# A change to a kernel

A Trainium2 kernel in raw Bass. Each change is traced through the code before it is run; then its result is given, and at the end why.

## The kernel

This version passes the check below. Parts that the changes do not touch are left out, as marked.

~~~python
from contextlib import ExitStack
import concourse.bass as bass
from concourse import mybir
F32 = mybir.dt.float32
F32R = mybir.dt.float32r
BF16 = mybir.dt.bfloat16
I32 = mybir.dt.int32
ALU = mybir.AluOpType
ACT = mybir.ActivationFunctionType
AX = mybir.AxisListType
P = 128
LN_EPS = 1e-5
# ... lines 13 to 21 left out
class FfnSems:
    def __init__(self, sem, tag):
# ... lines 24 to 28 left out
        self.xn2_done = sem(tag + "xn2_done")
        self.xnT_done = sem(tag + "xnT_done")
        self.xf_done = sem(tag + "xf_done")
        self.xhi_done = sem(tag + "xhi_done")
# ... lines 33 to 38 stand in the diff
        self.scw_done = sem(tag + "scw_done")
        self.scwT_done = sem(tag + "scwT_done")
        self.wT_done = sem(tag + "wT_done")
        self.w_stored = sem(tag + "w_stored")
# ... lines 43 to 51 left out
class AttentionSems:
    def __init__(self, sem):
# ... lines 54 to 62 left out
        self.qlo_done = sem("a_qlo_done")
        self.sc_done = sem("a_sc_done")
        self.max_done = sem("a_max_done")
        self.exp_done = sem("a_exp_done")
        self.tp_done = sem("a_tp_done")
        self.pT_done = sem("a_pT_done")
# ... lines 69 to 72 left out
        self.fin_done = sem("a_fin_done")
def macaron_kernel(nc, x, Qw, Kw, Vw, Wg, bias_corr, W1, W2, Ws1, Ws2, out):
    B, S, D = x.shape
    E, I, _ = W1.shape
    NT = B * S // P
    TG = 4
    GT = TG * P
    NG = NT // TG
    F = E * I + Ws1.shape[0]
    NCH = F // P
    NC = E * I // P
    QT = S // P
    EG = E // N_GRP
    UN = 2
    AHEAD = 4
# ... lines 88 to 90 left out
    PREP = 4
# ... lines 92 to 96 left out
    scratch = nc.dram_tensor("scratch", [2, NG, E, GT], F32, kind="Internal").ap()
    with ExitStack() as ctx:
        def sb(name, shape, dt=F32):
            return ctx.enter_context(nc.sbuf_tensor(name, shape, dt))
        def sem(name):
            return ctx.enter_context(nc.semaphore(name))
# ... lines 103 to 113 left out
        wgT = sb("wgT", [P, E])
# ... lines 115 to 135 left out
        x_f = sb("x_f", [P, UN, GT])
        x_hi = sb("x_hi", [P, UN, GT], F32R)
        x_lo = sb("x_lo", [P, UN, GT], F32R)
        scores = sb("scores", [P, UN, TG, E])
# ... lines 140 to 181 left out
        HQ = QT // 2
# ... lines 183 to 185 left out
        psum = ctx.enter_context(nc.psum_tensor("psum", [P, 8, 512], F32))
        up_ps = [psum[:, b, :] for b in range(HB)]
        o_ps = [psum[:, 3, :], psum[:, 4, :]]
        tr_ps = psum[:, 5, :]
        lg_ps = psum[:, 6, :]
        wT_ps = psum[:, 7, :]
        sc_ps = [psum[:, 0:2, :].rearrange("p a n -> p (a n)"), psum[:, 2:4, :].rearrange("p a n -> p (a n)")]
        tp_ps = psum[:, 4:6, :].rearrange("p a n -> p (a n)")
        misc_ps = psum[:, 6, :]
# ... lines 195 to 206 left out
        FF = [FfnSems(sem, "f0_"), FfnSems(sem, "f1_")]
        AT = AttentionSems(sem)
        def wait(eng, s, value):
            if not (isinstance(value, int) and value <= 0):
                eng.wait_ge(s, value)
        def nothing(step):
# ... lines 213 to 215 left out
        def _(sp):
# ... lines 217 to 221 left out
            sp.dma_start(bias_bc[:], bias_corr.rearrange("(a e) -> a e", a=1).broadcast_to([P, E])).then_inc(bias_in, 16)
# ... lines 223 to 228 left out
            def ffn(phase):
                F = FF[phase]
                def spread(n, u):
                    sp.wait_ge(F.wT_done, n + 1)
# ... lines 233 to 235 left out
                    if phase == 1 and isinstance(n, int) and n < UN:
                        if n == 0:
                            sp.wait_ge(FF[0].s_done, NG * NCH)
                        else:
                            sp.wait_ge(AT.u_done, 2 * B)
                    if not (isinstance(n, int) and n < 2):
                        sp.wait_ge(F.s_done, NCH * (n - 1) + 1)
                    for e in range(P // I):
                        src = scratch[phase, bass.ds(n, 1)].rearrange("n (c e) t -> (n e) c t", e=P // I)[e:e + 1]
                        sp.dma_start(wb[e * I:(e + 1) * I, u], src.broadcast_to([I, NC, GT])).then_inc(F.w_loaded, 16)
# ... lines 246 to 262 left out
            sp.wait_ge(stored, 16 * NG)
        @block.gpsimd
        def _(pool):
# ... lines 266 to 277 left out
            def inv_std(S_, n, var, out_, readers):
                pool.wait_ge(S_.var_done, n + 1)
                for r, count in readers:
                    wait(pool, r, count)
# ... lines 282 to 284 left out
            def ffn(F):
                def norm_root(g):
                    pool.wait_ge(F.wsum_done, g + 1)
                    wait(pool, F.scw_done, g)
# ... lines 289 to 314 left out
                def body(i, last):
                    for u in range(UN):
                        g = i * UN + u
                        for c in range(NCH):
                            j = u * NCH + c
                            if c == 0 and not last:
                                inv(g + PREP)
                            if c == 1 and not last:
                                norm_root(g + 2)
                            if c == 6 and not last:
                                x_lo_part(g + 2, u)
                            if last and F is FF[0] and j == 4:
                                attention_inv(0)
                            if not (last and j + AHEAD >= UN * NCH):
                                lo_part(i * (UN * NCH) + j + AHEAD, (j + AHEAD) % (UN * NCH))
# ... lines 330 to 339 left out
        def _(sc):
# ... lines 341 to 346 left out
            def normalise(F, g, t):
                if t == 0:
                    sc.wait_ge(F.shift_done, g + 1)
                    wait(sc, F.xnT_done, g)
                ins = nc.scalar.activation(xn[:, t, :], x_sb[:, bass.ds(g * TG + t, 1), :].rearrange("p t d -> p (t d)"),
                                           ACT.Identity, bias=shift[:, t:t + 1], scale=rstd[:, t:t + 1])
                if t == TG // 2 - 1:
                    ins.then_inc(F.xn_done, 1)
            def ffn(F, phase):
                def x_copy(g, u, src):
                    sc.wait_ge(F.xnT_done, g + 1)
                    wait(sc, F.xlo_done, g - 1)
                    wait(sc, F.lg_done, g - 1)
                    copy(x_f[:, u, :], src).then_inc(F.xf_done, 1)
                def x_hi_copy(g, u):
                    sc.wait_ge(F.xf_done, g + 1)
                    wait(sc, F.up_done, NCH * (g - 1))
# ... lines 364 to 374 stand in the diff
                    copy(wT[:], src[0:E, :]).then_inc(F.wT_done, 1)
                def oT_copy(g, u):
                    sc.wait_ge(F.down_done, NCH * (g + 1))
                    wait(sc, F.oTr_done, g)
                    copy(oT[:], o_ps[u]).then_inc(F.oT_copied, 1)
                def square(m, j):
                    sc.wait_ge(F.s_done, m + 1)
                    wait(sc, F.down_done, m + 1 - RING)
# ... lines 383 to 387 left out
                        normalise(F, n, t)
                def opening():
                    first_half(0)
# ... lines 391 to 403 stand in the diff
                    first_half(2)
# ... lines 405 to 427 stand in the diff
                    for u in range(UN):
                        g = i * UN + u
                        for c in range(NCH):
                            j = u * NCH + c
# ... lines 432 to 438 stand in the diff
                                x_hi_copy(g + 2, u)
                            if c == 7 and not last:
                                wT_copy(g + 2, wT_ps)
                            if c == 8 and not last:
                                x_copy(g + PREP, u, tr_ps)
# ... lines 444 to 454 stand in the diff
            def attention(close_ffn, start_ffn, lead_ffn):
                A = AT
                def z_hi_copy(b, u, half, src):
                    sc.wait_ge(A.t_done, 2 * b + half + 1)
                    copy(z_hi[:, u, half * 512:half * 512 + 512], src).then_inc(A.zhi_done, 1)
                def q_hi_copy(b, u, half, src):
                    sc.wait_ge(A.q_done, 2 * b + half + 1)
                    copy(q_hi[u][:, half * 512:half * 512 + 512], src).then_inc(A.qhi_done, 1)
                def uT_copy(b, half):
                    sc.wait_ge(A.u_done, 2 * b + half + 1)
                    wait(sc, A.out_done, 2 * (b - 1) + half + 1)
                    copy(uT[:, half, :], u_ps).then_inc(A.uT_done, 1)
                def exp(b, t, u):
                    m = QT * b + t
                    sc.wait_ge(A.max_done, m + 1)
                    wait(sc, A.tp_done, m + 1 - PR)
                    w = (t + 1) * P
                    nc.scalar.activation(prob[:, t % PR, 0:w], sc_ps[t % 2][:, 0:w], ACT.Exp, bias=nmax[:, u, t:t + 1],
                                         accum_out=rsum[:, u, t:t + 1]).then_inc(A.exp_done, 1)
                def pT_copy(b, t):
# ... lines 475 to 477 left out
                    if t % HQ == 0:
                        wait(sc, A.u_done, 2 * (b - 1) + half + 1)
                    copy(pT[half][:, 0:t + 1, q0:q0 + P],
                         tp_ps[:, 0:(t + 1) * P].rearrange("p (k q) -> p k q", q=P)).then_inc(A.pT_done, 1)
                def begin(k):
# ... lines 483 to 488 left out
                def body(i, first, last):
                    for u in range(UN):
                        b = i * UN + u
                        old = not (first and u == 0)
                        new = not (last and u == UN - 1)
                        for t in range(QT):
                            if t == 0 and not old:
                                close_ffn()
                            if t >= 2:
                                pT_copy(b, t - 2)
                            elif old:
                                pT_copy(b - 1, QT + t - 2)
                            if t == 7 and new:
                                q_hi_copy(b + 1, 1 - u, 0, misc_ps)
                            exp(b, t, u)
                            if t == 3:
                                q_hi_copy(b, u, 1, q_ps)
                            if t == 3 and old:
                                uT_copy(b - 1, 1)
                            if t == 0 and old:
                                uT_copy(b - 1, 0)
                            if t == 1 and old:
                                z_hi_copy(b, u, 1, z_ps)
                            if t == 5 and new:
                                z_hi_copy(b + 1, 1 - u, 0, misc_ps)
                            if last:
                                start_ffn(u * QT + t)
                def run():
                    body(0, True, False)
# ... lines 518 to 525 stand in the diff
                        lead_ffn(c)
                    uT_copy(B - 1, 1)
                    lead_ffn(AHEAD - 1)
                return begin, run
            def weights_hi(w):
                sc.wait_ge(wt_done, w + 1)
                src = wt_ps[w]
                flat = lambda a, k: a[:, 4 * k:4 * k + 4, :].rearrange("p c n -> p (c n)")
                if w < 2:
                    copy(flat(w1_hi, w), src).then_inc(wt_hi, 1)
                elif w < 4:
# ... lines 537 to 539 left out
                    copy(flat(w2_hi, w - 2), src).then_inc(wt_hi, 1)
                else:
                    copy(w1_hi[:, NC, :], src[:, 0:P])
                    copy(w2_hi[:, NC, :], src[:, P:2 * P])
                    copy(qkT[:].rearrange("p c n -> p (c n)"), src[:, 2 * P:4 * P]).then_inc(wt_hi, 1)
            def attention_matrix():
                copy(identb[:], ident[:]).then_inc(m_copied, 1)
                sc.wait_ge(m_done, 1)
                copy(m_f[:], wT_ps[:, 0:P], scale=float(D) ** -0.5).then_inc(m_copied, 1)
                sc.wait_ge(m_copied, 2)
                copy(m_hi[:], m_f[:]).then_inc(m_hi_done, 1)
            sc.wait_ge(const_done, 5)
            opening0, _, lead0, run0, close0 = ffn(FF[0], 0)
            _, start1, lead1, run1, close1 = ffn(FF[1], 1)
            opening0()
# ... lines 555 to 563 stand in the diff
            tt = nc.vector.tensor_tensor
            f32 = lambda ap: ap.bitcast(F32)
            v.wait_ge(const_done, 5)
            nc.vector.memset(cand[:, :, E:E + 4], ABSENT).then_inc(FF[0].stat, 1)
# ... lines 568 to 570 left out
            def weights_lo(w):
                v.wait_ge(wt_hi, w + 1)
                src = wt_ps[w]
                flat = lambda a, k: a[:, 4 * k:4 * k + 4, :].rearrange("p c n -> p (c n)")
                if w < 2:
                    tt(flat(w1_lo, w), src, f32(flat(w1_hi, w)), ALU.subtract).then_inc(wt_lo, 1)
                elif w < 4:
                    tt(flat(w2_lo, w - 2), src, f32(flat(w2_hi, w - 2)), ALU.subtract).then_inc(wt_lo, 1)
                else:
                    tt(w1_lo[:, NC, :], src[:, 0:P], f32(w1_hi[:, NC, :]), ALU.subtract)
                    tt(w2_lo[:, NC, :], src[:, P:2 * P], f32(w2_hi[:, NC, :]), ALU.subtract).then_inc(wt_lo, 1)
# ... lines 582 to 591 left out
            def norm_eps(S_, n, mv_, tiles, base):
                v.wait_ge(S_.stat, base + (n + 1) * (2 * tiles))
                nc.vector.tensor_scalar(mv_[:, 0:tiles, 1], mv_[:, 0:tiles, 1], LN_EPS, None, ALU.add).then_inc(S_.var_done, 1)
            def ffn(F, phase):
# ... lines 596 to 598 left out
                def norm_shift(g):
                    v.wait_ge(F.rstd_done, g + 1)
                    wait(v, F.xn_done, g)
                    wait(v, F.xn2_done, g)
# ... lines 603 to 606 left out
                def mean(g):
                    wait(v, F.shift_done, g)
                    norm_mean(F, g, bn, mv, TG, base)
                    norm_eps(F, g, mv, TG, base)
                def normalise(g, t):
                    v.wait_ge(F.shift_done, g + 1)
                    wait(v, F.xnT_done, g)
                    ins = nc.vector.tensor_scalar(xn[:, t, :], x_sb[:, bass.ds(g * TG + t, 1), :].rearrange("p t d -> p (t d)"),
                                                  rstd[:, t:t + 1], shift[:, t:t + 1], ALU.mult, ALU.add)
                    if t == TG - 1:
                        ins.then_inc(F.xn2_done, 1)
                def route(g, u, part):
                    done = [sum(STEPS[:part])]
                    score = scores[:, u]
                    def do(ins):
                        ins.then_inc(F.route, 1)
# ... lines 623 to 625 left out
                    def newton(part_):
                        if part_ == 0:
                            do(nc.vector.scalar_tensor_tensor(inv_u[:], inv[:], -0.5, score, ALU.mult, ALU.mult))
                        if part_ == 1:
                            do(tt(inv_w[:], inv_u[:], inv[:], ALU.mult))
                        if part_ == 2:
# ... lines 632 to 637 stand in the diff
                                                   ALU.mult, ALU.add))
                    if part == 1:
                        ch = choice[:].rearrange("p t (g e) -> p (t g) e", e=EG)
                        after(1)
# ... lines 642 to 703 left out
                    if part == 7:
# ... lines 705 to 708 left out
                        wait(v, F.scw_done, g)
                        do(nc.vector.scalar_tensor_tensor(chosen_root[:], marked[:, :, 0:E], PICKED, root[:], ALU.is_ge, ALU.mult))
                    if part == 8:
# ... lines 712 to 714 left out
                        nc.vector.tensor_scalar(wsum[:], wsum[:], ROUTE_EPS, 1.0 / ROUTE_SCALE,
                                                ALU.add, ALU.mult).then_inc(F.wsum_done, 1)
                    if part == 9:
                        v.wait_ge(F.norm_done, g + 1)
                        wait(v, F.scwT_done, g)
# ... lines 720 to 722 left out
                def gate(g, c, m, j, u):
# ... lines 724 to 726 left out
                    wait(v, F.sq_done, m + 1 - RING)
                    s_, h_ = s_sb[:, j % RING, :], up_ps[j % HB]
                    if c < NC:
                        ins = nc.vector.scalar_tensor_tensor(s_, h_, 0.0, wb[:, u, c, :], ALU.max, ALU.mult)
                    else:
                        ins = nc.vector.tensor_scalar(s_, h_, 0.0, None, ALU.max)
                    ins.then_inc(F.s_done, 1)
                def residual(g):
                    v.wait_ge(F.oTr_done, g + 1)
                    xs = x_sb[:, bass.ds(g * TG, TG), :].rearrange("p t d -> p (t d)")
                    nc.vector.scalar_tensor_tensor(xs, tr_ps, 0.5, xs, ALU.mult, ALU.add).then_inc(F.res_done, 1)
# ... lines 738 to 741 left out
                def route_parts(n, *parts):
                    for part in parts:
                        route(n, n % UN, part)
                def opening():
# ... lines 746 to 761 left out
                    route_parts(1, 0, 1)
# ... lines 763 to 765 left out
                    weights_lo(4)
                    route_parts(1, 2, 3, 4, 5, 6, 7, 8)
                    v.wait_ge(x_rest, 16)
                    stats(PREP, range(TG))
# ... lines 770 to 788 stand in the diff
                    start(17 + c)
                def body(i, first, last, extra):
                    for u in range(UN):
                        g = i * UN + u
                        for c in range(NCH):
                            j = u * NCH + c
                            m = i * (UN * NCH) + j
                            if j + AHEAD < UN * NCH:
                                gate(g + (c + AHEAD) // NCH, (c + AHEAD) % NCH, m + AHEAD, j + AHEAD, (j + AHEAD) // NCH)
                            elif not last:
                                gate(g + 1, (c + AHEAD) % NCH, m + AHEAD, (j + AHEAD) % (UN * NCH), 0)
                            if not last:
                                if c == 0:
                                    mean(g + PREP)
                                if c == 1:
                                    stats(g + PREP + 1, range(2))
                                if c == 3:
                                    stats(g + PREP + 1, range(2, TG))
                                    norm_shift(g + PREP)
                                if 3 <= c < 3 + TG // 2:
                                    normalise(g + PREP, c - 3 + TG // 2)
                                for part in ((7,), (8,), (), (), (9,), (), (), (), ())[c]:
                                    route(g + 2, u, part)
                                for part in ((), (), (), (0,), (1,), (2,), (3,), (4,), (5, 6))[c]:
                                    route(g + 3, 1 - u, part)
# ... lines 814 to 826 stand in the diff
            def attention(close_ffn, start_ffn, lead_ffn):
                A = AT
                def z_lo_part(b, u, half, src):
                    v.wait_ge(A.zhi_done, 2 * b + half + 1)
                    cs = slice(half * 512, half * 512 + 512)
                    tt(z_lo[:, u, cs], src, f32(z_hi[:, u, cs]), ALU.subtract).then_inc(A.zlo_done, 1)
                def q_lo_part(b, u, half, src):
                    v.wait_ge(A.qhi_done, 2 * b + half + 1)
                    cs = slice(half * 512, half * 512 + 512)
                    tt(q_lo[u][:, cs], src, f32(q_hi[u][:, cs]), ALU.subtract).then_inc(A.qlo_done, 1)
# ... lines 837 to 842 left out
                def mean(b):
                    wait(v, A.zn_done, 2 * b)
                    norm_mean(A, b, a_bn, a_mv, QT, 0)
                def normalise(b, u, half):
                    v.wait_ge(A.rstd_done, b + 1)
                    wait(v, A.u_done, 2 * (b - 1))
                    for t in range(half * HQ, (half + 1) * HQ):
                        ins = nc.vector.tensor_scalar(zn[:, u, t, :], x_sb[:, bass.ds(b * QT + t, 1), :].rearrange("p t d -> p (t d)"),
                                                      a_mv[:, t, 0:1], a_rstd[:, t:t + 1], ALU.subtract, ALU.mult)
                    ins.then_inc(A.zn_done, 1)
                def finish(b, u, half):
                    v.wait_ge(A.exp_done, QT * b + (half + 1) * HQ)
                    nc.vector.reciprocal(rinv[:, half, :], rsum[:, u, half * HQ:(half + 1) * HQ]).then_inc(A.rinv_done, 1)
                    v.wait_ge(A.out_done, 2 * b + half + 1)
                    v.wait_ge(A.rinv_done, 2 * b + half + 1)
                    for t in range(HQ):
                        xs = x_sb[:, bass.ds(b * QT + half * HQ + t, 1), :].rearrange("p t d -> p (t d)")
                        ins = nc.vector.scalar_tensor_tensor(xs, misc_ps[:, t * P:(t + 1) * P], rinv[:, half, t:t + 1], xs,
                                                             ALU.mult, ALU.add)
                    ins.then_inc(A.fin_done, 1)
                def begin(k):
# ... lines 864 to 882 left out
                def body(i, first, last):
                    for u in range(UN):
                        b = i * UN + u
                        old = not (first and u == 0)
                        new = not (last and u == UN - 1)
                        for t in range(QT):
                            if t == 5 and old:
                                finish(b - 1, 1 - u, 1)
                            row_max(b, t, u)
                            if t == 0 and not old:
                                close_ffn()
                                v.wait_ge(FF[0].res_done, NG)
                            if t < 2 and new:
                                stats(b + 1, t)
                            if t == 2 and old:
                                z_lo_part(b, u, 1, z_ps)
                                finish(b - 1, 1 - u, 0)
                            if t == 2 and new:
                                mean(b + 1)
                            if t == 3 and new:
                                norm_eps(A, b + 1, a_mv, QT, 0)
                            if t == 3:
                                q_lo_part(b, u, 1, q_ps)
                            if t == 3 and new:
                                normalise(b + 1, 1 - u, 0)
                            if t == 5 and new:
                                z_lo_part(b + 1, 1 - u, 0, misc_ps)
                                normalise(b + 1, 1 - u, 1)
                            if t == 7 and new:
                                q_lo_part(b + 1, 1 - u, 0, misc_ps)
                            if last:
                                start_ffn(u * QT + t)
                def run():
                    body(0, True, False)
                    with v.Fori(1, B // UN - 1) as i:
                        body(i, False, False)
                    body(B // UN - 1, False, True)
# ... lines 920 to 939 stand in the diff
            mm = nc.tensor.matmul
            def split3(out_, l_hi, l_lo, r_hi, r_lo, start=True, stop=True):
                mm(out_, l_hi, r_hi, start=start, stop=False)
                mm(out_, l_hi, r_lo, start=False, stop=False)
                return mm(out_, l_lo, r_hi, start=False, stop=stop)
            def weights_transpose(w):
                dst = wt_ps[w]
# ... lines 947 to 957 left out
                for c, src in enumerate(srcs):
                    ins = nc.tensor.transpose(dst[:, c * P:(c + 1) * P], src, ident[:])
                ins.then_inc(wt_done, 1)
            def attention_matrix():
                pe.wait_ge(wt_hi, N_SETS)
                pe.wait_ge(FF[0].wT_done, UN)
                mm(wT_ps[:, 0:P], qkT[:, 0, :], qkT[:, 1, :], start=True, stop=True).then_inc(m_done, 1)
            def ffn(F, phase):
                def xn_transpose(g, dst):
                    pe.wait_ge(F.xn_done, g + 1)
                    pe.wait_ge(F.xn2_done, g + 1)
# ... lines 969 to 979 stand in the diff
                    wait(pe, F.wT_done, g)
                    for t in range(TG):
                        ins = nc.tensor.transpose(dst[0:E, t * P:(t + 1) * P], scw[:, t, :], ident[:])
                    ins.then_inc(F.scwT_done, 1)
                def up(g, c, m, j, u):
                    if c == 0:
                        pe.wait_ge(F.xlo_done, g + 1)
                    wait(pe, F.s_done, m + 1 - HB)
                    split3(up_ps[j % HB], w1_hi[:, c, :], w1_lo[:, c, :], x_hi[:, u, :], x_lo[:, u, :]).then_inc(F.up_done, 1)
                def down(g, c, m, j, u):
                    if c == 0:
                        wait(pe, F.oT_copied, g - 1)
# ... lines 992 to 999 left out
                def o_transpose(g, copied):
                    pe.wait_ge(F.oT_copied, g + 1)
                    pe.wait_ge(F.xf_done, copied)
                    wait(pe, F.res_done, g)
                    for t in range(TG):
                        ins = nc.tensor.transpose(tr_ps[:, t * P:(t + 1) * P], oT[:, t * P:(t + 1) * P], ident[:])
                    ins.then_inc(F.oTr_done, 1)
                def opening():
                    pe.wait_ge(const_done, 2)
                    pe.wait_ge(wg_in, 16)
# ... lines 1010 to 1028 stand in the diff
                    attention_matrix()
                    pe.wait_ge(wt_hi, N_SETS)
# ... lines 1031 to 1046 stand in the diff
                    up(0, c, c, c, 0)
                def body(i, first, last, extra):
                    for u in range(UN):
                        g = i * UN + u
                        for c in range(NCH):
                            j = u * NCH + c
                            m = i * (UN * NCH) + j
                            if j + AHEAD < UN * NCH:
                                up(g + (c + AHEAD) // NCH, (c + AHEAD) % NCH, m + AHEAD, j + AHEAD, (j + AHEAD) // NCH)
# ... lines 1056 to 1062 stand in the diff
                                w_transpose(g + 2, wT_ps)
                            if c == 7 and not last:
                                wait(pe, F.xf_done, g + PREP)
                                wait(pe, F.res_done, g)
# ... lines 1067 to 1080 stand in the diff
            def attention(close_ffn, start_ffn, lead_ffn):
                A = AT
                N1 = FF[1]
                def z_transpose(b, u, half, dst):
                    pe.wait_ge(A.zn_done, 2 * b + half + 1)
                    for t in range(HQ):
                        ins = nc.tensor.transpose(dst[:, t * P:(t + 1) * P], zn[:, u, half * HQ + t, :], ident[:])
                    ins.then_inc(A.t_done, 1)
                def q_product(b, u, half, dst):
                    pe.wait_ge(A.zlo_done, 2 * b + half + 1)
                    cs = slice(half * 512, half * 512 + 512)
                    split3(dst, m_hi[:], m_lo[:], z_hi[:, u, cs], z_lo[:, u, cs]).then_inc(A.q_done, 1)
                def score(b, t, u):
                    if t % HQ == 0:
                        pe.wait_ge(A.qlo_done, 2 * b + t // HQ + 1)
                    wait(pe, A.exp_done, QT * b + t - 1)
                    dst = sc_ps[t % 2]
                    w = (t + 1) * P
                    qs = slice(t * P, (t + 1) * P)
                    for c0 in range(0, w, 512):
                        c1 = min(c0 + 512, w)
                        ins = split3(dst[:, c0:c1], q_hi[u][:, qs], q_lo[u][:, qs], z_hi[:, u, c0:c1], z_lo[:, u, c0:c1],
                                     stop=(c1 < w))
                    mm(dst[:, t * P:w], identb[:], maskb[:], start=False, stop=True).then_inc(A.sc_done, 1)
                def prob_transpose(b, t):
# ... lines 1106 to 1111 stand in the diff
                def mix(b, u, half, k0, k1):
                    last = (half + 1) * HQ
                    if k0 == 0:
                        pe.wait_ge(A.pT_done, QT * b + last)
                        wait(pe, A.uT_done, 2 * b + half)
                    for k in range(k0, k1):
                        q0 = max(0, k - half * HQ) * P
                        ins = mm(u_ps[:, q0:], zn[:, u, k, :], pT[half][:, k, q0:], start=(k == 0), stop=(k == last - 1))
                    if k1 == last:
# ... lines 1121 to 1133 stand in the diff
                def begin(k):
                    if k == 10:
                        z_transpose(0, 0, 0, misc_ps)
                    if k == 12:
                        z_transpose(0, 0, 1, u_ps)
                    if k == 15:
                        q_product(0, 0, 0, misc_ps)
                def body(i, first, last):
                    for u in range(UN):
# ... lines 1143 to 1145 left out
                        for t in range(QT):
# ... lines 1147 to 1153 left out
                            if t == 2 and not old:
                                pe.wait_ge(FF[0].res_done, NG)
# ... lines 1156 to 1159 left out
                            if t == 1 and old:
                                values(b - 1, 0)
                                pe.wait_ge(A.exp_done, QT * b)
                                z_transpose(b, u, 1, z_ps)
                            if t == 3:
                                pe.wait_ge(A.exp_done, QT * b + 1)
# ... lines 1166 to 1172 left out
                            if t == 5 and new:
                                wait(pe, A.fin_done, 2 * b)
                                z_transpose(b + 1, 1 - u, 0, misc_ps)
                            if t == 7:
                                mix(b, u, 0, 0, HQ)
                            if last:
                                start_ffn(u * QT + t)
                def run():
                    pe.wait_ge(m_ready, 1)
                    body(0, True, False)
                    with pe.Fori(1, B // UN - 1) as i:
                        body(i, False, False)
                    body(B // UN - 1, False, True)
# ... lines 1186 to 1210 stand in the diff
def kernel(**inputs):
    import numpy as _np
    import concourse.bacc as _bacc
    from concourse import mybir as _mybir
# ... lines 1215 to 1226 left out
~~~

## The check

Each version is built for the chip and then run in the instruction-level simulator with its race detector on. The run must end, and the outputs must be finite and agree with the reference within bounds. A version can fail by a data race, a semaphore race, a deadlock, NaN or inf, wrong values, a read of memory that it has not written, or a refusal by the build. The simulator fills memory that was never written with NaN and refuses most reads of bytes that still belong to an earlier tile.

## Change 1, to the kernel above

~~~diff
--- before.py
+++ after.py
@@ -33,6 +33,8 @@
         self.xlo_done = sem(tag + "xlo_done")
         self.lg_done = sem(tag + "lg_done")
         self.sig_done = sem(tag + "sig_done")
+        self.denom_done = sem(tag + "denom_done")
+        self.score_done = sem(tag + "score_done")
         self.route = sem(tag + "route")
         self.wsum_done = sem(tag + "wsum_done")
         self.norm_done = sem(tag + "norm_done")
@@ -364,11 +366,11 @@
                     if phase == 1 and isinstance(g, int) and g < UN:
                         sc.wait_ge(AT.sc_done, QT * (B - 1))
                     copy(x_hi[:, u, :], x_f[:, u, :]).then_inc(F.xhi_done, 1)
-                def sigmoid(g, u):
+                def sigmoid(g, u, src, by_exp=False):
                     sc.wait_ge(F.lg_done, g + 1)
                     wait(sc, F.wsum_done, g - 1)
-                    nc.scalar.activation(scores[:, u].rearrange("p t e -> p (t e)"), lg_ps[:, 0:TG * E],
-                                         ACT.Sigmoid).then_inc(F.sig_done, 1)
+                    nc.scalar.activation(scores[:, u].rearrange("p t e -> p (t e)"), src[:, 0:TG * E],
+                                         ACT.Exp if by_exp else ACT.Sigmoid, scale=-1.0 if by_exp else 1.0).then_inc(F.sig_done, 1)
                 def wT_copy(g, src):
                     sc.wait_ge(F.scwT_done, g + 1)
                     wait(sc, F.w_stored, 16 * g)
@@ -391,13 +393,13 @@
                     sc.wait_ge(wgT_done, 1)
                     copy(wgT[:], lg_ps[:, 0:E]).then_inc(wgT_copied, 1)
                     x_copy(0, 0, tr_ps)
-                    sigmoid(0, 0)
+                    sigmoid(0, 0, lg_ps)
                     first_half(1)
                     x_hi_copy(0, 0)
                     weights_hi(0)
                     weights_hi(1)
                     x_copy(1, 1, tr_ps)
-                    sigmoid(1, 1)
+                    sigmoid(1, 1, lg_ps)
                     weights_hi(2)
                     weights_hi(3)
                     x_hi_copy(1, 1)
@@ -405,23 +407,23 @@
                     x_copy(2, 0, tr_ps)
                     wT_copy(0, wT_ps)
                     weights_hi(4)
-                    sigmoid(2, 0)
+                    sigmoid(2, 0, lg_ps)
                     first_half(3)
                     x_copy(3, 1, tr_ps)
                     wT_copy(1, wT_ps)
                     attention_matrix()
                 def start(k):
                     for n in range(PREP):
-                        if k == (1, 5, 9, 12)[n]:
+                        if k == (1, 3, 9, 11)[n]:
                             first_half(n)
-                        if k == (2, 7, 10, 13)[n]:
-                            x_copy(n, n % UN, misc_ps)
-                        if n < 3 and k == (3, 8, 11)[n]:
-                            sigmoid(n, n % UN)
+                        if k == (2, 4, 10, 12)[n]:
+                            x_copy(n, n % UN, tr_ps)
+                        if n < 3 and k == (3, 5, 11)[n]:
+                            sigmoid(n, n % UN, tr_ps, by_exp=True)
                         if n < 2 and k == (8, 9)[n]:
                             x_hi_copy(n, n)
-                        if n < 2 and k == (14, 16)[n]:
-                            wT_copy(n, (misc_ps, wT_ps)[n])
+                        if n < 2 and k == (13, 16)[n]:
+                            wT_copy(n, (tr_ps, wT_ps)[n])
                 def lead(c):
                     square(c, c)
                 def body(i, first, last, extra):
@@ -432,7 +434,7 @@
                             if c == 0 and not (first and u == 0):
                                 oT_copy(g - 1, 1 - u)
                             if c == 3 and not last:
-                                sigmoid(g + 3, 1 - u)
+                                sigmoid(g + 3, 1 - u, lg_ps)
                             if 4 <= c < 4 + TG // 2 and not last:
                                 normalise(F, g + PREP, c - 4)
                             if c == 6 and not last:
@@ -444,11 +446,11 @@
                             if not (last and j + AHEAD >= UN * NCH):
                                 square(i * (UN * NCH) + j + AHEAD, (j + AHEAD) % (UN * NCH))
                             extra(j)
-                def run(extra):
-                    body(0, True, False, nothing)
+                def run(first_extra, last_extra):
+                    body(0, True, False, first_extra)
                     with sc.Fori(1, NG // UN - 1) as i:
                         body(i, False, False, nothing)
-                    body(NG // UN - 1, False, True, extra)
+                    body(NG // UN - 1, False, True, last_extra)
                 def close():
                     oT_copy(NG - 1, (NG - 1) % UN)
                 return opening, start, lead, run, close
@@ -518,8 +520,8 @@
                     with sc.Fori(1, B // UN - 1) as i:
                         body(i, False, False)
                     body(B // UN - 1, False, True)
+                    uT_copy(B - 1, 0)
                     pT_copy(B - 1, QT - 2)
-                    uT_copy(B - 1, 0)
                     pT_copy(B - 1, QT - 1)
                     start_ffn(16)
                     for c in range(AHEAD - 1):
@@ -555,9 +557,9 @@
             for c in range(AHEAD):
                 lead0(c)
             begin_attention, run_attention = attention(close0, start1, lead1)
-            run0(begin_attention)
+            run0(nothing, begin_attention)
             run_attention()
-            run1(nothing)
+            run1(nothing, nothing)
             close1()
         @block.vector
         def _(v):
@@ -632,6 +634,11 @@
                             do(nc.vector.scalar_tensor_tensor(inv[:], inv_w[:], 1.5, inv[:], ALU.add, ALU.mult))
                     if part == 0:
                         v.wait_ge(F.sig_done, g + 1)
+                        if phase == 1 and isinstance(g, int) and g < 3:
+                            nc.vector.tensor_scalar(score, score, 1.0, None, ALU.add).then_inc(F.denom_done, 1)
+                            v.wait_ge(F.denom_done, g + 1)
+                            nc.vector.reciprocal(score, score).then_inc(F.score_done, 1)
+                            v.wait_ge(F.score_done, g + 1)
                         wait(v, F.wsum_done, g)
                         do(tt(choice[:], score, bias_bc[:].unsqueeze(1).to_broadcast([P, TG, E]), ALU.add))
                         do(nc.vector.tensor_scalar(inv[:].bitcast(I32), score.bitcast(I32), -0.5, float(RSQRT_GUESS),
@@ -770,19 +777,20 @@
                     route_parts(1, 9)
                     v.wait_ge(m_hi_done, 1)
                     tt(m_lo[:], m_f[:], f32(m_hi[:]), ALU.subtract).then_inc(m_ready, 1)
+                    route_parts(2, 0, 1, 2, 3)
                 def start(k):
                     for n in range(PREP + 1):
-                        if k == (0, 2, 8, 11, 15)[n]:
+                        if k == (0, 2, 8, 10, 14)[n]:
                             if n == 0:
                                 v.wait_ge(AT.fin_done, 2 * (B - 3))
                             stats(n, range(TG))
                             if n < PREP:
                                 mean(n)
-                        if n < PREP and k == (1, 3, 9, 12)[n]:
+                        if n < PREP and k == (1, 3, 9, 11)[n]:
                             second_half(n)
-                    for n, slots in ((0, {5: (0, 1), 6: (2, 3), 7: (4, 5), 8: (6,), 9: (7, 8), 11: (9,)}),
-                                     (1, {10: (0, 1), 11: (2, 3), 12: (4,), 13: (5, 6), 14: (7, 8), 16: (9,)}),
-                                     (2, {17: (0, 1), 18: (2, 3), 19: (4, 5), 20: (6,)})):
+                    for n, slots in ((0, {4: (0, 1), 5: (2,), 6: (3,), 7: (4, 5), 8: (6,), 9: (7, 8), 10: (9,)}),
+                                     (1, {10: (0, 1), 11: (2, 3), 12: (4, 5), 13: (6,), 14: (7, 8), 15: (9,)}),
+                                     (2, {15: (0, 1), 16: (2, 3), 17: (4, 5), 18: (6,)})):
                         route_parts(n, *slots.get(k, ()))
                 def lead(c):
                     gate(0, c, c, c, 0)
@@ -814,13 +822,13 @@
                             if c == 2 and not (first and u == 0):
                                 residual(g - 1)
                             extra(j)
-                def run(extra):
+                def run(first_extra, last_extra):
+                    body(0, True, False, first_extra)
                     if phase == 1:
                         v.wait_ge(AT.fin_done, 2 * B)
-                    body(0, True, False, nothing)
                     with v.Fori(1, NG // UN - 1) as i:
                         body(i, False, False, nothing)
-                    body(NG // UN - 1, False, True, extra)
+                    body(NG // UN - 1, False, True, last_extra)
                 def close():
                     residual(NG - 1)
                 return opening, start, lead, run, close
@@ -920,20 +928,21 @@
                     b, u = B - 1, (B - 1) % UN
                     start_ffn(16)
                     finish(b, u, 0)
-                    for c in range(AHEAD - 1):
+                    for c in range(AHEAD):
                         lead_ffn(c)
-                    finish(b, u, 1)
-                    lead_ffn(AHEAD - 1)
-                return begin, run
+                def end(k):
+                    if k == 0:
+                        finish(B - 1, (B - 1) % UN, 1)
+                return begin, run, end
             opening0, _, lead0, run0, close0 = ffn(FF[0], 0)
             _, start1, lead1, run1, close1 = ffn(FF[1], 1)
             opening0()
             for c in range(AHEAD):
                 lead0(c)
-            begin_attention, run_attention = attention(close0, start1, lead1)
-            run0(begin_attention)
+            begin_attention, run_attention, end_attention = attention(close0, start1, lead1)
+            run0(nothing, begin_attention)
             run_attention()
-            run1(nothing)
+            run1(end_attention, nothing)
             close1()
         @block.tensor
         def _(pe):
@@ -969,11 +978,11 @@
                     for t in range(TG):
                         ins = nc.tensor.transpose(dst[:, t * P:(t + 1) * P], xn[:, t, :], ident[:])
                     ins.then_inc(F.xnT_done, 1)
-                def logits(g, u):
+                def logits(g, u, dst):
                     pe.wait_ge(F.xf_done, g + 1)
                     wait(pe, F.sig_done, g)
                     for t in range(TG):
-                        ins = mm(lg_ps[:, t * E:(t + 1) * E], x_f[:, u, t * P:(t + 1) * P], wgT[:], start=True, stop=True)
+                        ins = mm(dst[:, t * E:(t + 1) * E], x_f[:, u, t * P:(t + 1) * P], wgT[:], start=True, stop=True)
                     ins.then_inc(F.lg_done, 1)
                 def w_transpose(g, dst):
                     pe.wait_ge(F.scw_done, g + 1)
@@ -1010,19 +1019,19 @@
                     nc.tensor.transpose(lg_ps[:, 0:E], wg_raw[:], ident[0:E, 0:E]).then_inc(wgT_done, 1)
                     xn_transpose(0, tr_ps)
                     pe.wait_ge(wgT_copied, 1)
-                    logits(0, 0)
+                    logits(0, 0, lg_ps)
                     weights_transpose(0)
                     weights_transpose(1)
                     pe.wait_ge(F.xf_done, 1)
                     xn_transpose(1, tr_ps)
-                    logits(1, 1)
+                    logits(1, 1, lg_ps)
                     weights_transpose(2)
                     weights_transpose(3)
                     pe.wait_ge(F.xf_done, 2)
                     xn_transpose(2, tr_ps)
                     weights_transpose(4)
                     w_transpose(0, wT_ps)
-                    logits(2, 0)
+                    logits(2, 0, lg_ps)
                     pe.wait_ge(F.xf_done, 3)
                     xn_transpose(3, tr_ps)
                     w_transpose(1, wT_ps)
@@ -1031,16 +1040,14 @@
                     pe.wait_ge(wt_lo, N_SETS)
                 def start(k):
                     for n in range(PREP):
-                        if k == (2, 7, 10, 13)[n]:
-                            wait(pe, F.sig_done, n if n < 3 else 0)
-                            pe.wait_ge(*((AT.fin_done, 2 * (B - 3) + 1), (AT.qlo_done, 2 * (B - 1) + 1),
-                                         (AT.fin_done, 2 * (B - 2) + 1), (AT.fin_done, 2 * (B - 1)))[n])
-                            xn_transpose(n, misc_ps)
-                        if n < 3 and k == (3, 8, 11)[n]:
-                            logits(n, n % UN)
-                    if k == 14:
+                        if k == (2, 4, 10, 12)[n]:
+                            pe.wait_ge(*((AT.pT_done, QT * (B - 2)), (F.sig_done, 1), (AT.pT_done, QT * (B - 1)), (F.sig_done, 3))[n])
+                            xn_transpose(n, tr_ps)
+                        if n < 3 and k == (3, 5, 11)[n]:
+                            logits(n, n % UN, tr_ps)
+                    if k == 13:
                         pe.wait_ge(F.xf_done, PREP)
-                        w_transpose(0, misc_ps)
+                        w_transpose(0, tr_ps)
                     if k == 16:
                         w_transpose(1, wT_ps)
                 def lead(c):
@@ -1056,7 +1063,7 @@
                             elif not last:
                                 up(g + 1, (c + AHEAD) % NCH, m + AHEAD, (j + AHEAD) % (UN * NCH), 0)
                             if c == 2 and not last:
-                                logits(g + 3, 1 - u)
+                                logits(g + 3, 1 - u, lg_ps)
                             if c == 2 and not (first and u == 0):
                                 o_transpose(g - 1, NG + 2 if last else g + PREP)
                             if c == 6 and not last:
@@ -1067,14 +1074,13 @@
                                 xn_transpose(g + PREP, tr_ps)
                             down(g, c, m, j, u)
                             extra(j)
-                def run(extra):
+                def run(first_extra, last_extra):
                     if phase == 1:
                         pe.wait_ge(AT.pT_done, QT * B)
-                        pe.wait_ge(AT.fin_done, 2 * B)
-                    body(0, True, False, nothing)
+                    body(0, True, False, first_extra)
                     with pe.Fori(1, NG // UN - 1) as i:
                         body(i, False, False, nothing)
-                    body(NG // UN - 1, False, True, extra)
+                    body(NG // UN - 1, False, True, last_extra)
                 def close():
                     o_transpose(NG - 1, NG + 2)
                 return opening, start, lead, run, close
@@ -1106,6 +1112,8 @@
                     m = QT * b + t
                     pe.wait_ge(A.exp_done, m + 1)
                     wait(pe, A.pT_done, m)
+                    if t == HQ and isinstance(b, int) and b >= B - 2:
+                        pe.wait_ge(*((N1.sig_done, 2), (N1.wT_done, 1))[b - (B - 2)])
                     for k in range(t + 1):
                         ins = nc.tensor.transpose(tp_ps[:, k * P:(k + 1) * P], prob[:, t % PR, k * P:(k + 1) * P], ident[:])
                     ins.then_inc(A.tp_done, 1)
@@ -1121,13 +1129,10 @@
                         ins.then_inc(A.u_done, 1)
                 def values(b, half):
                     pe.wait_ge(A.uT_done, 2 * b + half + 1)
-                    if isinstance(b, int) and (b, half) in ((B - 3, 1), (B - 2, 0), (B - 2, 1), (B - 1, 0)):
-                        pe.wait_ge(*{(B - 3, 1): (N1.sig_done, 1), (B - 2, 0): (N1.sig_done, 2), (B - 2, 1): (N1.sig_done, 3),
-                                     (B - 1, 0): (N1.wT_done, 1)}[b, half])
-                    elif half == 0:
+                    if half == 0 and not (isinstance(b, int) and b == B - 1):
                         pe.wait_ge(A.qlo_done, 2 * b + 3)
                     else:
-                        pe.wait_ge(A.fin_done, 2 * b + 1)
+                        pe.wait_ge(A.fin_done, 2 * b + half)
                     for t in range(HQ):
                         ins = mm(misc_ps[:, t * P:(t + 1) * P], uT[:, half, t * P:(t + 1) * P], vw[:], start=True, stop=True)
                     ins.then_inc(A.out_done, 1)
@@ -1186,25 +1191,30 @@
                     b, u = B - 1, (B - 1) % UN
                     prob_transpose(b, QT - 2)
                     values(b, 0)
+                    pe.wait_ge(A.exp_done, QT * B)
+                    lead_ffn(0)
                     prob_transpose(b, QT - 1)
                     start_ffn(16)
-                    pe.wait_ge(A.exp_done, QT * B)
-                    for c in range(AHEAD - 1):
+                    for c in range(1, AHEAD - 1):
                         lead_ffn(c)
                     pe.wait_ge(N1.wT_done, UN)
                     mix(b, u, 1, 0, QT)
-                    values(b, 1)
                     lead_ffn(AHEAD - 1)
-                return begin, run
+                def end(k):
+                    if k == 0:
+                        values(B - 1, 1)
+                    if k == 1:
+                        pe.wait_ge(A.fin_done, 2 * B)
+                return begin, run, end
             opening0, _, lead0, run0, close0 = ffn(FF[0], 0)
             _, start1, lead1, run1, close1 = ffn(FF[1], 1)
             opening0()
             for c in range(AHEAD):
                 lead0(c)
-            begin_attention, run_attention = attention(close0, start1, lead1)
-            run0(begin_attention)
+            begin_attention, run_attention, end_attention = attention(close0, start1, lead1)
+            run0(nothing, begin_attention)
             run_attention()
-            run1(nothing)
+            run1(end_attention, nothing)
             close1()
 _INS = ["L0_attn_x", "L0_attn_Qw", "L0_attn_Kw", "L0_attn_Vw", "L0_ffn_Wg", "L0_ffn_bias_corr", "L0_ffn_W1", "L0_ffn_W2",
         "L0_ffn_Ws1", "L0_ffn_Ws2"]
~~~

### Trace

1. Hunks in order.
 - Two semaphores, `denom_done` and `score_done`.
 - `sigmoid` takes a source and can run `Exp` with scale -1 into `scores`.
 - Scalar `start`: slots move, and sources become `tr_ps` (bank 5).
 - `run` takes a first and a last extra.
 - `uT_copy(B - 1, 0)` moves before `pT_copy(B - 1, QT - 2)`.
 - Vector route part 0: add and reciprocal in place on `scores`.
 - Vector opening gains route 2 parts 0 to 3, and the `start` slots move.
 - Vector `fin_done` wait moves after body 0. `finish(B-1, .., 1)` moves to extra 0.
 - PE: `logits` takes a destination, and `start` uses bank 5 with new waits.
 - PE `run` loses the `fin_done` wait.
 - `prob_transpose` gains a wait at `t == HQ`, and the waits in `values` are rewritten.
 - PE tail: `lead_ffn(0)` goes earlier, and `values(B-1, 1)` goes to extra 0.

2. Constants. The nine-entry part tuples give NCH = 9 and NC = 8. `start_ffn(u * QT + t)` followed by `start_ffn(16)` gives QT = 8 and HQ = 4. Does `run` keep matching callers? Scalar, Vector and PE all call `run0(nothing, begin_attention)`. Phase 1 gets two arguments on each. PE and Vector unpack the third return value. Closed.

3. Does phase 0 lose or repeat routing of group 2? Vector `lead(c)` ends with `start(17 + c)`, in phase 0 too. The old slots 17 to 20 held parts 0 to 6. The new slots 17 and 18 hold (4,5) and (6), while 0 to 3 sit at 15 and 16, which phase 0 never calls. `route_parts(2, 0, 1, 2, 3)` in the opening supplies them once. Its wait `wsum_done >= 2` is met by route 1 part 8, issued earlier. `sig_done >= 3` comes from `sigmoid(2, 0, lg_ps)`, whose `wsum_done >= 1` is also earlier. Closed.

4. Sigmoid by Exp: exp(-x), plus 1, reciprocal, gives 1/(1+exp(-x)). Which groups? `by_exp` is used for n = 0, 1, 2, and the correction is guarded by `phase == 1 and isinstance(g, int) and g < 3`. Group 3 comes from body 0 with `ACT.Sigmoid` and fails g < 3. Both sides agree. `denom_done` and `score_done` reach 1, 2, 3 and are waited at g + 1. The Trainium skill's VectorE page warns that DRAIN does not protect a same-engine read after write; both semaphores supply that protection. Neither add nor reciprocal goes through `do`, so `F.route` counts are unchanged. Overwriting `scores` slot 0 for g = 2 waits `wsum_done >= 1`.

5. Bank 5 under attention. `tp_ps` covers banks 4 and 5, and a transpose of tile t writes (t+1)*128 columns, so t = 0..3 stay in bank 4. The tail leaves QT-2 and QT-1, so step t handles tile t-2. The PE lines of the step are left out, but the scalar copies show t-2 too.
 - k=2: `xn_transpose(0, tr_ps)` waits `pT_done >= QT*(B-2)`, so every bank-5 read of batch B-3 is over.
 - k=3: `logits` waits `xf_done >= 1`, so `x_copy(0)` has read bank 5.
 - k=4: waits `sig_done >= 1`.
 - k=5: `logits(1)` waits `xf_done >= 2`.
 - k=6: tile 4 returns to bank 5 and waits `sig_done >= 2`.
 - k=10: waits `pT_done >= QT*(B-1)`; k=11: `xf_done >= 3`; k=12: `sig_done >= 3`; k=13: `xf_done >= 4`.
 - k=14: tile 4 of B-1 waits `wT_done >= 1`, the copy out of `tr_ps`.
 Each bank-5 reuse has a wait on its last reader. Other traffic then is in bank 4, a different bank as the PSUM page requires.

6. Can those waits cycle? At k=3 scalar runs `first_half(1)` (`shift_done >= 2`), then `sigmoid(0)`. Vector makes shift 2 in `second_half(1)` at k=3, needing `xn_done >= 1` (k=1) and `xnT_done >= 1` (PE k=2). PE k=4 needs `sig_done` 1, and nothing before it on scalar or Vector needs PE k=4. `sigmoid(1)` at scalar k=5 needs PE k=5, ahead of PE tile 4 at k=6. `first_half(3)` at k=11 needs `xnT_done >= 3`, from PE k=10. `x_copy(3)` at k=12 needs `xlo_done >= 2`, previously needed at 13. Pool's order is left out, but its other inputs come no later: `mean(3)` went from 11 to 10, and the `wsum_done` parts stay at 9 and 14. `w_transpose(0)` at 13 needs `scw_done` 1 from part 9 at k=10. Part 9 of group 1 at k=15 needs `scwT_done` 1 from PE k=13. No cycle appears.

7. Route buffers. At k=10 and k=15, the loop runs the lower n first, so part 9 precedes the next group's parts 0 and 1. Body slots already start the next group's part 0 before part 9, so this order is a stricter one. `stats(4)` at k=14 follows `mean(3)` at 10, and the mean of 4 is still in body.

8. Bank 6. `values(b, 0)` for b < B-1 waits `qlo_done >= 2b + 3`, covering the z and q reads for b+1. For B-1 it waits `fin_done >= 2(B-1)`, the last reader being `finish(B-2, .., 1)` at t=5. Half 1 waits 2b+1. In phase 1, extra 0 writes bank 6, extra 1 waits `fin_done >= 2*B`, and only then does c=2 issue `logits(3, .., lg_ps)`. Closed.

9. Tail. PE: tile 6, `values(B-1, 0)` needing `uT_done` 2B-1. Scalar now does that copy first, and it needs only the mix at t=7. `exp_done >= QT*B` precedes `lead_ffn(0)` in bank 0. After tile 7 come `w_transpose(1)` and leads 1 and 2. The mix then waits `wT_done >= 2`, so bank 7 is free if `u_ps` is there. Lead 3 waits `s_done >= 1`. Vector needs `out_done` 2B-1, then up 1 to 4; none depends on `values(B-1, 1)`. Scalar leads 0..2 precede `uT_copy(B-1, 1)` and need s 1..3, whose ups come before the mix. Closed.

10. Body 0 of phase 1. Vector c=0: gate 4 needs `up_done` 5, which PE issues before `down` and extra 0. Then `finish` waits `out_done >= 2B`. PE stops at extra 1 for `fin_done` 2B. Vector's gate 5 comes after `finish`, so Vector waits for nothing past PE c=0. No deadlock.

11. What did the removed Vector wait guard? Body 0's own FFN steps read `x_sb` only through group 6 (`stats(g + PREP + 1)`), that is batch 3, and, the `finish` in extra 0 apart, the last batch is touched after the moved wait if B exceeds 4. B is not printed; a non-empty `Fori(1, B // UN - 1)` implies at least 6. Gates 3 and 4 now write `s_sb` before the last `finish`. Gate 3 waits on `up(3)`, issued after the mix, and matmuls complete in program order, so reads of `pT` and `zn` are over. Whether `s_sb` shares bytes with `uT` stands in left-out lines.

12. Weighing. No fault is established. The riskiest new access is PE writing `tr_ps` inside live attention, closed on entry by `pT_done >= QT*(B-2)` and on return by the `t == HQ` wait. Left-out aliases and Pool order remain a modest risk. The forecast is a pass.

Verdict before the run: it passes the check (chance of passing: 80 in 100).

### Result

The version passed the check.

## Why change 1 passed

A near version deadlocked:

~~~text
DeadlockException: Deadlock detected!
simulate(): machine quiescent with 58 timeline(s) still parked — deadlock:
  core 0 I-2277: parked on SemWait { wait: SyncWait { sync_type: semaphore, id: 136, ant_name: Some("f0_route"), wait_mode: sem_ge_imm, wait_value: Some(92), wait_reg: None }, receive_overhead_ns: 7 }
  core 0 I-306: parked on SemWait { wait: SyncWait { sync_type: semaphore, id: 146, ant_name: Some("f0_sq_done"), wait_mode: sem_ge_imm, wait_value: Some(2), wait_reg: None }, receive_overhead_ns: 35 }
[cut]
~~~

From that version to this one:

~~~diff
--- before.py
+++ after.py
@@ -778,4 +778,5 @@
                     v.wait_ge(m_hi_done, 1)
                     tt(m_lo[:], m_f[:], f32(m_hi[:]), ALU.subtract).then_inc(m_ready, 1)
+                    route_parts(2, 0, 1, 2, 3)
                 def start(k):
                     for n in range(PREP + 1):
~~~

The easiest break lay in phase 0, outside the part being retuned. `start(k)` is shared: Vector's `lead(c)` ends with `start(17 + c)` in both phases, so phase 0 only executes slots 17 and up. Change 1 moved group 2's parts 0 to 3 to slots 15 and 16 and left `17: (4, 5), 18: (6,)`. Phase 0 would therefore skip those parts. The added opening line `route_parts(2, 0, 1, 2, 3)` restores them once, after `route_parts(1, 9)`. Phase 1 does not run `opening`, so nothing is doubled.

The near version lacks only that line. Its run parks on `f0_route` with `wait_value: Some(92)`. Each `do` adds one to `F.route`, so the increments of the four missing parts never arrive. The wait is likely Vector's `after(...)` in part 4 of group 2; `after` and `STEPS` are left out, so 92 cannot be recounted. The `f0_sq_done` wait at 2 is likely a consequence: with Vector stuck, further gates and squares stop. The rule comes from the code and the message: a cumulative wait needs every earlier counted step to be issued.

The bank 5 reuse also holds, through `AT.pT_done`, `N1.sig_done` and `N1.wT_done`. The pass is a simulator result and settles nothing about a chip.

The trace in hindsight. The forecast was right. Step 3 decided it: it saw that phase 0 never calls slots 15 and 16 and that the opening supplies the parts once, exactly what the near version shows. One detail of step 6 is false: at k=3 scalar's loop takes n = 0 first, so `sigmoid(0)` comes before `first_half(1)`, not after it. That order lets `sig_done` reach 1 sooner and puts `first_half(1)` behind `sigmoid(0)`, which waits for PE's `logits(0)` at k=3, ahead of the `xn_transpose(1)` at k=4 that needs `first_half(1)`, so the step's conclusion stands. Steps 5 and 6 rested partly on left-out lines (PE's step body, Pool's order), step 9 on the unprinted value of HB and on the bank of `u_ps`. Step 11 left open whether `s_sb` shares bytes with `uT`; the result shows no fault from it in the simulator, while the layout itself stays unprinted. The clean run likewise closes the doubt over Pool's order for the checked run.

To carry over. When work is moved between numbered slots of a routine that two phases share, list which slots each phase really calls, and check that every part feeding a cumulative semaphore is still issued exactly once in each phase.
